# A change to a kernel

A Trainium2 kernel in raw Bass. Each change is traced through the code before it is run; then its result is given, and at the end why.

## The kernel

This version passes the check below. Parts that the changes do not touch are left out, as marked.

~~~python
from collections import namedtuple
from contextlib import ExitStack
import concourse.bass as bass
from concourse import mybir
ALU = mybir.AluOpType
ACT = mybir.ActivationFunctionType
AX_X = mybir.AxisListType.X
F32 = mybir.dt.float32
F32R = mybir.dt.float32r
F16 = mybir.dt.float16
I32 = mybir.dt.int32
U16 = mybir.dt.uint16
N = 625
NT = 5
NP = N // NT
NPC = NP + 1
NC = NT * NPC
BANK = 512
PART = (NC // 4 * 2 + 2, NC - NC // 4 * 2 - 2)
LEFT = BANK - PART[0]
TILES_LEFT = BANK - 3 * NPC
NODES_LEFT = BANK - 3 * NP
E = 10625
EP = 125
EC = E // EP
SLOT = 128
LOT = 6
UNIT = 3
# ... lines 29 to 40 left out
    def sem(name):
        made.append(nc.alloc_semaphore(f"{tag}_{name}"))
        return made[-1]
# ... lines 44 to 54 left out
def row_scales(v, then, dve, inverted, rooted, count, moments, stats, var, rstd, tmp, tiles):
    at = slice(tiles[0], tiles[-1] + 1)
# ... lines 57 to 112 left out
def layer_buffers(nc, tag, ctx, width, out_width, mean, relations):
    fc = width // 128
    made = {}
    def sb(name, shape, dt):
        made[name] = ctx.enter_context(nc.sbuf_tensor(f"{tag}_{name}", shape, dt))
# ... lines 118 to 133 left out
    made["ps_g"] = ctx.enter_context(nc.psum_tensor(f"{tag}_ps_g", [128, 2, 2 * BANK], F32))
# ... lines 135 to 138 left out
def layer(nc, block, sem, buffers, index, before, tag, h, parts, a, width, out_width, bias, w_rel, relations,
# ... lines 140 to 217 left out
    def _(act):
# ... lines 219 to 252 left out
        if norm:
            for i, group in enumerate(GROUPS):
                at = slice(group[0], group[-1] + 1)
# ... lines 256 to 265 left out
    def _(dve):
        v = nc.vector
        chain = [0]
        def then(ins):
            chain[0] += 1
            ins.then_inc(step, 1)
            dve.wait_ge(step, chain[0])
# ... lines 273 to 280 left out
        def take(s, first, last, relation=None):
            for d in range(NT):
                dve.wait_ge(o_summed, s * NT + d + 1)
                ps = ps_o[0:NP, d % 2, :, 0:half]
                to = (x if into_x else h)[:, d, 0:out_width].rearrange("p (a o) -> p a o", a=2)
# ... lines 286 to 316 left out
        def normalise_group(i, group):
            at = slice(group[0], group[-1] + 1)
# ... lines 319 to 376 left out
    def _(pe):
        t = nc.tensor
        def products(s):
            for d in range(NT):
# ... lines 381 to 384 left out
                for a_half in range(2):
                    cols = slice(a_half * half, (a_half + 1) * half)
                    for f in range(fc):
# ... lines 388 to 394 left out
                        mm = t.matmul(out, g_lo[:, f, rows], w_hi[:, f, cols], start=False, stop=(f == fc - 1))
# ... lines 396 to 398 left out
        def over_edges(s):
            for f in range(fc):
# ... lines 401 to 407 left out
                for k in range(NT):
                    if not mean and f == 0 and index > 0:
                        wait_rows(k)
                    for part, rows in enumerate((h_hi, h_lo)):
                        for p in range(2):
                            at, cols = (LEFT, slice(0, PART[0])) if p == 0 else (BANK, slice(PART[0], NC))
                            mm = t.matmul(ps_g[:, buf, at:at + PART[p]], rows[:, k, f * 128:(f + 1) * 128],
# ... lines 415 to 417 left out
        if root:
            for f in range(fc):
                if f >= 2:
                    pe.wait_ge(g_ready, f - 1)
                for d in range(NT):
                    if f == 0:
                        wait_rows(d)
                    at = TILES_LEFT + column(d)
                    mm = t.transpose(ps_g[:, f % 2, at:at + NP], h[:, d, f * 128:(f + 1) * 128], ident[0:NP, 0:NP])
                mm.then_inc(g_summed, 1)
            products(0)
        if mean:
            with pe.Fori(0, relations) as r:
                pe.wait_ge(a_ready, r + 2)
                if count_rows:
                    pe.wait_ge(g_ready, step_of(r) * fc)
                    for d in range(NT):
                        for k in range(NT):
                            mm = t.matmul(ps_g[0:NP, 1, 2 * d:2 * d + 2], a[:, k, column(d):column(d) + NP], ones[:],
# ... lines 437 to 445 left out
def prepare(nc, tag, types, units, src, dst, etype, x_dram, w_root, bias, w_first, x, h, ident, slot_dst, src_index,
# ... lines 447 to 450 left out
    tiles = UNIT * units
# ... lines 452 to 463 left out
    with ExitStack() as ctx:
        def sb(name, shape, dt):
            return ctx.enter_context(nc.sbuf_tensor(f"{tag}_{name}", shape, dt))
        sem = semaphores(nc, tag, ctx)
        raw = sb("raw", [EP, 3, EC], I32)
        key = sb("key", [EP, EC], F16)
        loads = sb("loads", [EP, 2, EC], F16)
        iota = sb("iota", [SLOT, tiles], F16)
# ... lines 472 to 494 left out
        node_iota = early[:, 6 * types * EC - NP * group:6 * types * EC].rearrange("p (s t) -> p s t", t=group)
# ... lines 496 to 499 left out
        ends = sb("ends", [types, 1], F32)
# ... lines 501 to 506 left out
        tile_of = sb("tile_of", [EP, EC], F16)
        slot_of = sb("slot_of", [EP, EC], F16)
        slot_iota = sb("slot_iota", [EP, SLOT, chunk], F16)
        tile_iota = sb("tile_iota", [EP, tiles, chunk], F16)
        is_slot = sb("is_slot", [EP, SLOT, chunk], F16)
        slot_flat = sb("at_slot", [SLOT, 2 * 2 * SLOT * chunk], F16)
        tile_flat = sb("is_tile", [SLOT, 2 * tiles * chunk], F16)
        at_slot = slot_flat[0:EP].rearrange("p (b i s c) -> p b i s c", b=2, i=2, c=chunk)
        is_tile = tile_flat[0:EP].rearrange("p (b t c) -> p b t c", b=2, c=chunk)
# ... lines 516 to 521 left out
        count = sb("count", [NP, NT, units], F16)
# ... lines 523 to 553 left out
        bank = ctx.enter_context(nc.psum_tensor(f"{tag}_ps", [SLOT, 8, BANK], F32))
# ... lines 555 to 578 left out
        consts_ready = sem("consts_ready")
# ... lines 580 to 582 left out
        iotas_ready = sem("iotas_ready")
# ... lines 584 to 635 left out
        def _(sp):
# ... lines 637 to 647 left out
            for at in halves():
                sp.dma_start(rows.rearrange("(k p) f -> p k f", p=NP)[at], h[at, :, 0:width]).then_inc(rows_stored, 16)
# ... lines 650 to 665 left out
        def _(pool):
            g = nc.gpsimd
            def count_up(to, pattern, base=0, channel=0):
                g.iota(to, pattern, base=base, channel_multiplier=channel,
                       allow_small_or_imprecise_dtypes=True).then_inc(consts_ready, 1)
            def keep(to, op, pattern, fill):
                g.affine_select(out=to, in_=to, compare_op=op, fill=fill, base=0, pattern=pattern, channel_multiplier=-1)\
                    .then_inc(consts_ready, 1)
            count_up(iota[:], [[1, tiles]])
            g.memset(ones[:], 1.0).then_inc(consts_ready, 1)
            g.memset(lower[:], 1.0).then_inc(consts_ready, 1)
            g.memset(earlier[:], 1.0).then_inc(consts_ready, 1)
            g.memset(diagonal[:], 0.0).then_inc(consts_ready, 1)
            g.memset(upto[:], 1.0).then_inc(consts_ready, 1)
            pool.wait_ge(consts_ready, 6)
# ... lines 681 to 684 left out
            g.memset(ident[:], 0.0).then_inc(consts_ready, 1)
            g.memset(ones_f[:], 1.0).then_inc(consts_ready, 1)
            g.memset(empty_rows[:], 0.0).then_inc(consts_ready, 1)
            g.memset(zeros[:], 0.0).then_inc(consts_ready, 1)
# ... lines 689 to 691 left out
            pool.wait_ge(consts_ready, 17)
# ... lines 693 to 701 left out
        def _(act):
# ... lines 703 to 705 left out
            act.wait_ge(consts_ready, 1)
            s.copy(key_iota, iota[0:EP, 0:types].unsqueeze(2).broadcast_to([EP, types, EC])).then_inc(key_iota_ready, 1)
            act.wait_ge(consts_ready, 10)
            s.copy(earlier_keys, earlier[:].unsqueeze(2).broadcast_to([EC, EC, types])).then_inc(earlier_ready, 1)
            s.copy(diagonal_keys, diagonal[:].unsqueeze(2).broadcast_to([types, types, EC])).then_inc(diagonal_ready, 1)
            s.copy(slot_iota[:], iota[0:EP, 0:SLOT].unsqueeze(2).broadcast_to([EP, SLOT, chunk])).then_inc(iotas_ready, 1)
            s.copy(tile_iota[:], iota[0:EP, :].unsqueeze(2).broadcast_to([EP, tiles, chunk])).then_inc(iotas_ready, 1)
            act.wait_ge(inverted, 1)
            s.activation(rstd[:], rstd[:], ACT.Sqrt).then_inc(rooted, 1)
            act.wait_ge(consts_ready, 18)
            s.copy(ident16[:], ident[:]).then_inc(iotas_ready, 1)
# ... lines 717 to 720 left out
            for f in range(fc):
                act.wait_ge(turned, f + 1)
                s.copy(root_g[:, f, 0:4 * NP], bank[:, 2 * (f % 2), 0:4 * NP])
                s.copy(root_g[:, f, 4 * NP:N], bank[:, 2 * (f % 2) + 1, 0:NP]).then_inc(root_g_ready, 1)
            s.copy(node_iota, iota[:, 1:NP + 1].unsqueeze(2).broadcast_to([SLOT, NP, group])).then_inc(node_iota_ready, 1)
            act.wait_ge(rows_stored, 32)
            def take(n):
                act.wait_ge(o_summed, n + 1)
                s.copy(h[:, n // 2, n % 2 * half:(n % 2 + 1) * half], bank[0:NP, 4 + n % 2, 0:half]).then_inc(o_taken, 1)
            take(0)
            mid = SLOT // 2
            s.copy(rank_iotas[:, 0:mid, :],
                   rank_iota[0:NP, 0:mid].unsqueeze(2).broadcast_to([NP, mid, part_units])).then_inc(rank_iota_ready, 1)
            take(1)
            s.copy(rank_iotas[:, mid:SLOT, :],
                   rank_iota[0:NP, mid:SLOT].unsqueeze(2).broadcast_to([NP, mid, part_units])).then_inc(rank_iota_ready, 1)
# ... lines 737 to 739 left out
            s.copy(node_number[:], node_col[:].unsqueeze(2).broadcast_to([NP, NT, units])).then_inc(rank_iota_ready, 1)
# ... lines 741 to 745 left out
            s.copy(count_rows[:, 4 * NP:N], bank[0:units, 1, 0:NP]).then_inc(count_rows_ready, 1)
# ... lines 747 to 753 left out
        def _(dve):
            v = nc.vector
            chain = [0]
            def then(ins):
                chain[0] += 1
                ins.then_inc(step, 1)
                dve.wait_ge(step, chain[0])
# ... lines 761 to 788 left out
            v.tensor_scalar(behind[:], iota[0:types, 0:units], ends[:, 0:1], None, ALU.is_ge).then_inc(behind_ready, 1)
# ... lines 790 to 807 left out
            def slots_of_chunk(n):
                at = slice(n * chunk, (n + 1) * chunk)
                if n == 0:
                    dve.wait_ge(iotas_ready, 2)
# ... lines 812 to 827 left out
            v.tensor_scalar(same_type[:], type_row[:], type_col[:], None, ALU.is_equal).then_inc(same_ready, 1)
# ... lines 829 to 846 left out
            for n in range(tiles // group):
                if n >= 2:
                    dve.wait_ge(nodes_used, n - 1)
                v.tensor_tensor(is_node[:, n % 2], node_iota,
                                node_of[:, n * group:(n + 1) * group].unsqueeze(1).broadcast_to([SLOT, NP, group]),
                                ALU.is_equal).then_inc(nodes_ready, 1)
# ... lines 853 to 855 left out
            v.tensor_copy(count[:], by_tile).then_inc(count_ready, 1)
# ... lines 857 to 864 left out
            def is_rank_of(i):
                k, at = i // 2, slice(i % 2 * part_units, (i % 2 + 1) * part_units)
# ... lines 867 to 898 left out
            for b in range(2):
                at, ps = rows_of(b, 0)
                ins = v.tensor_copy(row_list[:, at, :], ps)
            ins.then_inc(list_ready, 1)
            for b in range(2):
                at, ps = rows_of(b, 1)
                ins = v.tensor_copy(row_cnt[:, at, :], ps)
            then(ins)
            for b in range(2):
                at, ps = rows_of(b, 2)
# ... lines 909 to 922 left out
        def _(pe):
# ... lines 924 to 928 left out
            def turn(f):
# ... lines 930 to 933 left out
                for d in range(NT):
                    mm = t.transpose(ps_turned(f, d), h[:, d, f * 128:(f + 1) * 128], ident[0:NP, 0:NP])
                mm.then_inc(turned, 1)
            def root(n):
# ... lines 938 to 945 left out
                for f in range(fc):
                    mm = t.matmul(out, root_g[:, f, n // 2 * NP:(n // 2 + 1) * NP], root_w[:, f, cols],
                                  start=False, stop=(f == fc - 1))
                mm.then_inc(o_summed, 1)
            def slots(n):
                pe.wait_ge(chunk_ready, n + 1)
                for c in range(chunk):
                    for i in range(2):
                        mm = t.matmul(ps_slot[:, i, 0:tiles], at_slot[:, n % 2, i, :, c], is_tile[:, n % 2, :, c],
                                      start=(n == 0 and c == 0 and i == 0),
                                      stop=(n == EC // chunk - 1 and c == chunk - 1), skip_group_check=True)
                mm.then_inc(chunk_used, 1)
            def counts(n):
                pe.wait_ge(nodes_ready, n + 1)
                for i in range(group):
                    tile = n * group + i
                    u, j = tile // UNIT, tile % UNIT
                    mm = t.matmul(ps_count[:, NT * u:NT * (u + 1)], is_node[:, n % 2, :, i], in_tile[:, :, tile],
                                  start=(j == 0), stop=(j == UNIT - 1), skip_group_check=True)
                mm.then_inc(nodes_used, 1)
            def invert(i):
                pe.wait_ge(ranks_ready, i + 1)
                k = i // 2
                for n in range(part_units):
                    u = i % 2 * part_units + n
                    mm = t.matmul(ps_row(u), is_rank[:, i % 2, :, n], load[:, k, :, :, u],
                                  start=(k == 0 and u % per_row == 0), stop=(k == NT - 1 and u in (per_row - 1, units - 1)),
                                  skip_group_check=True)
                mm.then_inc(ranks_used, 1)
            pe.wait_ge(consts_ready, 10)
            pe.wait_ge(keys_ready, 1)
            for k in range(types):
                mm = t.matmul(ps_tile[:, k, :], is_key[:, k, :], ones[0:EP, 0:2], start=True, stop=True, skip_group_check=True)
            mm.then_inc(tiles_summed, 1)
# ... lines 980 to 1025 left out
            for k in range(NT):
                mm = t.matmul(ps_distinct, ones[0:NP, 0:1], present[:, k, :], start=(k == 0), stop=(k == NT - 1),
                              skip_group_check=True)
            mm.then_inc(nodes_ranked, 1)
            pe.wait_ge(count_ready, 1)
            pe.wait_ge(iotas_ready, 3)
            pe.wait_ge(root_g_ready, fc)
            for k in range(NT):
                mm = t.matmul(ps_count_rows(k), count[:, k, :], ident16[0:NP, 0:NP], start=True, stop=True,
                              skip_group_check=True)
            mm.then_inc(counts_turned, 1)
            root(5)
            pe.wait_ge(count_rows_ready, 1)
            for k in range(NT):
                mm = t.matmul(ps_whole[:, k, :], count_rows[:, k * NP:(k + 1) * NP], same_type[:], start=True, stop=True,
                              skip_group_check=True)
            mm.then_inc(whole_summed, 1)
# ... lines 1043 to 1051 left out
            t.transpose(ps_list[0:tiles - SLOT, 1, :], flat[:, SLOT:tiles], ident[:]).then_inc(list_turned, 1)
            root(8)
            root(9)
# ... lines 1055 to 1061 stand in the diff
    fc = width // 128
    half = width // 2
    keys = second.kinds * NT * 2
    tiles2 = LOTS * keys
    room = LOTS * SLOT
# ... lines 1067 to 1073 stand in the diff
        sem = semaphores(nc, tag, ctx)
        src_now = sb("src_now", [SLOT, UNIT], I32)
        row_now = sb("row_now", [SLOT, UNIT], I32)
# ... lines 1077 to 1085 left out
        bank = ctx.enter_context(nc.psum_tensor(f"{tag}_ps", [SLOT, 8, BANK], F32))
        ps_flat = bank[:].rearrange("p b c -> p (b c)")
        ps_y = [ps_flat[:, j * width:(j + 1) * width] for j in range(UNIT)]
        ps_g = bank[:, 5:7, :]
# ... lines 1090 to 1096 stand in the diff
        zero = sb("zero", [EP, 1], F32)
# ... lines 1098 to 1105 stand in the diff
        again = sb("again", [1, 1], F32)
        slot_src2 = sb("slot_src2", [SLOT, tiles2], F16)
        slot_dst2 = sb("slot_dst2", [SLOT, tiles2], F32)
        cnt_flat = sb("cnt", [NP, keys * HALF], U16)
        cnt = cnt_flat[:].rearrange("p (k c) -> p k c", c=HALF)
# ... lines 1111 to 1118 stand in the diff
        val = sb("val", [EP, 3, EC], F32)
        node_tile = sb("node_tile", [EP, 2, EC], F32)
# ... lines 1121 to 1123 left out
        before = sb("before", [EP, keys], F32)
# ... lines 1125 to 1130 left out
        emb_count, emb_dim = second.emb.shape
# ... lines 1132 to 1152 left out
        consts_ready = sem("consts_ready")
        counted = sem("counted")
# ... lines 1155 to 1160 stand in the diff
        key_counted = sem("key_counted")
        key_copied = sem("key_copied")
        adj_stored = sem("adj_stored")
        step = sem("step")
        pass_step = sem("pass_step")
# ... lines 1166 to 1172 stand in the diff
            return nc.s_assert_within(k, 0, keys - 1, skip_runtime_bounds_check_because="two keys for each of key_units units")
        def pass_number(p):
            return nc.s_assert_within(p, 1, passes_max - 1, skip_runtime_bounds_check_because="passes_max bounds their number")
        def column_group(n):
            return nc.s_assert_within(n, 0, list_units - 1, skip_runtime_bounds_check_because="list_units bounds their number")
        def count_passes(eng):
            return eng.value_load(passes[0:1, 0:1], min_val=2, max_val=passes_max)
        def columns_again(eng):
            return eng.value_load(passes[0:1, 1:2], min_val=1, max_val=list_units)
        def keys_again(eng):
            return eng.value_load(passes[0:1, 2:3], min_val=1, max_val=keys)
        def kinds_again(eng):
            return eng.value_load(passes[0:1, 3:4], min_val=1, max_val=second.kinds)
        def tiles_again(eng):
            return eng.value_load(passes[0:1, 4:5], min_val=1, max_val=2 * NT)
        def tile_number(a):
            return nc.s_assert_within(a, 0, 2 * NT - 1, skip_runtime_bounds_check_because="two halves for each of NT tiles")
        def has_third(eng, u):
            return eng.value_load(plan[0:1, 1, bass.ds(u, 1)], min_val=0, max_val=1)
        def if_third(eng, third, body):
# ... lines 1193 to 1198 left out
        def sums_in_bank(i, tiles):
            per = per_bank(tiles)
            to = bank[:, 3 + i - 2, :] if is_spare(i) else ps_g[:, i % 2, :]
# ... lines 1202 to 1207 left out
        def _(sp):
            def load(u, first):
# ... lines 1210 to 1212 left out
                sp.dma_start(list_now[:], targets[bass.ds(u, 1), :].broadcast_to([SLOT, UNIT_COLS])).then_inc(list_loaded, 16)
# ... lines 1214 to 1225 left out
            sp.dma_start(emb_rows[:], second.emb.unsqueeze(0).broadcast_to([NP, emb_count, emb_dim])).then_inc(types_loaded, 16)
# ... lines 1227 to 1230 left out
            with sp.Fori(1, count_passes(sp)) as n:
                p = pass_number(n)
                again_keys = keys_again(sp)
                with sp.Fori(0, kinds_again(sp)) as kind:
                    with sp.Fori(0, tiles_again(sp)) as m:
                        k = key_number(2 * NT * kind + m)
                        sp.wait_ge(key_copied, keys * p + k + 2)
                        sp.dma_start(halves[bass.ds(k, 1), :, :].rearrange("a p c -> p (a c)"),
                                     cnt[:, bass.ds(k, 1), :].rearrange("p a c -> p (a c)")).then_inc(adj_stored, 16)
# ... lines 1240 to 1242 left out
        def _(pool):
# ... lines 1244 to 1246 left out
            def gather(u, n):
                nc.gpsimd.tensor_copy(src_now[:], src_index[:, bass.ds(UNIT * u, UNIT)]).then_inc(index_ready, 1)
# ... lines 1249 to 1253 left out
            def scatter(u, n, third):
                nc.gpsimd.tensor_copy(row_now[:], row_index[:, bass.ds(UNIT * u, UNIT)]).then_inc(index_ready, 1)
# ... lines 1256 to 1270 left out
            def thirds_to(u):
                return pool.value_load(plan[0:1, 2, bass.ds(u, 1)], min_val=0, max_val=units)
            def iota(to, pattern):
                nc.gpsimd.iota(to, pattern, base=0, channel_multiplier=0,
                               allow_small_or_imprecise_dtypes=True).then_inc(consts_ready, 1)
            nc.gpsimd.nop().then_inc(y_free, 1)
            nc.gpsimd.nop().then_inc(index_ready, 1)
            iota(key_iota[:], [[1, keys]])
            nc.gpsimd.memset(zero[:], 0.0).then_inc(consts_ready, 1)
            nc.gpsimd.memset(ones[:], 1.0).then_inc(consts_ready, 1)
            nc.gpsimd.memset(lower[:], 1.0).then_inc(consts_ready, 1)
            pool.wait_ge(consts_ready, 4)
# ... lines 1283 to 1292 stand in the diff
            gather(2, 3)
            scatter(0, 4, has_third(pool, 0))
            rest = pool.value_load(plan[0:1, 3, 1:2], min_val=0, max_val=units - 4)
            with pool.Fori(0, rest) as n:
# ... lines 1297 to 1300 left out
                nc.gpsimd.nop().then_inc(y_free, 1)
                scatter(u + 1, 2 * u + 6, has_third(pool, u + 1))
            rest = pool.value_load(plan[0:1, 3, 1:2], min_val=0, max_val=units - 4)
            last = nc.s_assert_within(rest, 0, units - 4, skip_runtime_bounds_check_because="units - 1 bounds their number")
            for i in range(2):
                added(last + i, has_third(pool, last + i), thirds_to(last + i))
                nc.gpsimd.nop().then_inc(y_free, 1)
# ... lines 1308 to 1310 left out
        def _(act):
            nc.scalar.preload_act_table(ACT.Copy)
            def split_e(u, j):
                if not (isinstance(u, int) and u == 0):
                    act.wait_ge(gathered[j], 16 * u)
                nc.scalar.copy(e_hi[:, j, :], e_raw[:, j, :]).then_inc(e_hi_ready, 1)
            def split_w(u, f):
                act.wait_ge(w_loaded[f], 16 * u + 16)
                nc.scalar.copy(w_hi[:, f, :], w_raw[:, f, :]).then_inc(w_hi_ready, 1)
            def copy_key(k):
                act.wait_ge(key_counted, k + 3)
                nc.scalar.copy(cnt[:, bass.ds(k, 1), :].rearrange("p a c -> p (a c)"), ps_b[0:NP, 0:HALF])\
                    .then_inc(key_copied, 1)
            def one_unit(u, key_pair=None, more=True):
                third = has_third(act, u)
                def split_g(tiles):
                    per = per_bank(tiles)
                    for f in range(0, fc, per):
                        act.wait_ge(g_summed, fc * u + f + per)
                        nc.scalar.copy(g_hi[:, f:f + per, 0:tiles * SLOT], sums_in_bank(f // per, tiles)).then_inc(g_hi_ready, per)
                        if f == 0:
                            split_w(u, fc - 1)
                if_third(act, third, split_g)
                if more:
                    for j in range(UNIT):
                        split_e(u + 1, j)
                for f in range(fc - 1 if more else 0):
                    act.wait_ge(w_used, fc * u + f + 1)
                    split_w(u + 1, f)
                    if f >= fc - 3 and key_pair is not None:
                        copy_key(key_number(2 * key_pair + f - (fc - 3)))
                def take_y(tiles):
                    act.wait_ge(w_used, fc * u + fc)
                    act.wait_ge(y_free, u + 1)
                    for j in range(tiles):
                        ins = nc.scalar.activation(y[:, j, :], ps_y[j], ACT.Copy,
                                                   scale=row_inv[:, bass.ds(UNIT * u + j, 1)])
                    ins.then_inc(y_ready, 2)
                if_third(act, third, take_y)
            for j in range(UNIT):
                split_e(0, j)
            for f in range(fc - 1):
# ... lines 1353 to 1365 stand in the diff
        def _(dve):
            v = nc.vector
            chain = [0]
            def then(ins):
# ... lines 1370 to 1376 stand in the diff
                for j in range(2, NT):
                    then(v.scalar_tensor_tensor(node_tile[:], val[:, 0:2, :], float(j * NP), node_tile[:],
                                                ALU.is_ge, ALU.add))
                then(v.scalar_tensor_tensor(loads[:, 0, :], node_tile[:, 0, :], float(-NP), val[:, 0, :], ALU.mult, ALU.add))
# ... lines 1381 to 1397 stand in the diff
                then(v.tensor_scalar(passes[:, 0:1], passes[:, 0:1], 2, None, ALU.max))
                then(v.tensor_scalar(again[:], most[:], float(room), None, ALU.is_gt))
                then(v.tensor_scalar(passes[:, 1:2], again[:], float(list_units - 1), 1.0, ALU.mult, ALU.add))
                for i, most_keys in ((2, keys), (3, second.kinds), (4, 2 * NT)):
                    then(v.tensor_scalar(passes[:, i:i + 1], again[:], float(most_keys - 1), 1.0, ALU.mult, ALU.add))
                then(v.tensor_scalar(before[:], ps_b[0:EP, 256:256 + keys], 1.0, None, ALU.subtract))
                then(v.tensor_tensor(before[:, 1:keys], before[:, 1:keys], ends[:, 0:keys - 1], ALU.subtract))
                for k in range(keys):
# ... lines 1406 to 1411 stand in the diff
                    then(v.tensor_tensor(place[:, 0:low * EC], place[:, 0:low * EC], place[:, (left - low) * EC:left * EC],
                                         ALU.add))
# ... lines 1414 to 1420 stand in the diff
                then(v.tensor_scalar(lo_i[:], pos_i[:], SLOT - 1, None, ALU.bitwise_and))
                then(v.tensor_copy(hi[:], hi_i[:]))
# ... lines 1423 to 1429 stand in the diff
                for t in range(emb_count):
                    ins = v.tensor_scalar(is_type[:, t, :], type_f[:], float(t), None, ALU.is_equal)
                then(ins)
                for t in range(emb_count):
                    for k in range(NT):
                        to = second.h[:, k, width:width + emb_dim]
                        if t == 0:
                            ins = v.tensor_scalar(to, emb_rows[:, t, :], is_type[:, t, k:k + 1], None, ALU.mult)
# ... lines 1438 to 1454 stand in the diff
                v.tensor_scalar(slot_dst2[:], ps_b[:, tiles2:2 * tiles2], 1.0, None, ALU.subtract).then_inc(lists_taken, 1)
                dve.wait_ge(lists_taken, 2 * p + 2)
                dve.sem_inc(waited, 1)
            def key_onehots(k, b, before=0):
                dve.wait_ge(key_counted, k + before + 1)
                at = slot_src2[:, bass.ds(LOTS * k, LOTS)]
                v.tensor_tensor(is_src[:, b], node_iotas[:], at.unsqueeze(1).broadcast_to([SLOT, NP, LOTS]), ALU.is_equal)
                for j in range(LOTS):
                    ins = v.tensor_scalar(is_dst[:, b, j, :], node_iota[:], slot_dst2[:, bass.ds(LOTS * k + j, 1)], None,
                                          ALU.is_equal)
                ins.then_inc(onehots_ready, 1)
            def make_pick(u):
                dve.wait_ge(list_loaded, 16 * u + 16)
                for j in range(UNIT):
                    ins = v.tensor_scalar(pick[:, j, :], list_now[:], slot_dst[:, bass.ds(UNIT * u + j, 1)], None,
                                          ALU.is_equal)
                ins.then_inc(picked, 1)
            def split_e(u, j):
                dve.wait_ge(e_hi_ready, UNIT * u + j + 1)
                v.tensor_tensor(e_lo[:, j, :], e_raw[:, j, :], e_hi[:, j, :].bitcast(F32), ALU.subtract)\
# ... lines 1475 to 1479 left out
            def one_unit(u, beside=None, more=True):
                third = has_third(dve, u)
                def split_g(tiles):
                    per = per_bank(tiles)
                    for f in range(0, fc, per):
                        dve.wait_ge(g_hi_ready, fc * u + f + per)
                        at = slice(0, tiles * SLOT)
                        v.tensor_tensor(g_lo[:, f:f + per, at], sums_in_bank(f // per, tiles),
                                        g_hi[:, f:f + per, at].bitcast(F32), ALU.subtract).then_inc(g_ready, per)
                        if f == 0:
                            split_w(u, fc - 1)
                if_third(dve, third, split_g)
                if not more:
                    return
                make_pick(u + 1)
                for j in range(UNIT):
                    split_e(u + 1, j)
                if beside is not None:
                    beside()
# ... lines 1499 to 1520 stand in the diff
            flat = adj_all[:].rearrange("p k c -> p (k c)")
            by_type = cnt.rearrange("p (t a) c -> p t (a c)", t=second.kinds)
# ... lines 1523 to 1530 left out
            with dve.Fori(1, count_passes(dve)) as n:
# ... lines 1532 to 1536 left out
                    dve.wait_ge(pass_step, PASS_STEPS * p - PASS_STEPS + done[0])
                then_again(v.tensor_scalar(rank[:], rank[:], float(room), None, ALU.subtract))
                tiles_of_edges(then_again)
# ... lines 1540 to 1546 stand in the diff
                again_keys = keys_again(dve)
                with dve.Fori(0, kinds_again(dve)) as kind:
                    with dve.Fori(0, tiles_again(dve)) as n:
                        k = key_number(2 * NT * kind + n)
                        key_onehots(k, 0, keys * p)
                        dve.wait_ge(key_counted, keys * p + k + 3)
                        for whole, i in ((half_rows, tile_number(n)), (cnt, k)):
                            at = whole[:, bass.ds(i, 1), :].rearrange("p a c -> p (a c)")
                            ins = v.tensor_tensor(at, at, ps_b[0:NP, 0:HALF], ALU.add)
                        ins.then_inc(key_copied, 1)
                dve.wait_ge(key_copied, keys * p + again_keys + 1)
                dve.sem_inc(waited, 1)
# ... lines 1559 to 1568 stand in the diff
                pe.wait_ge(key_copied, k + before + 1)
                pe.wait_ge(onehots_ready, k + before + 1)
                for j in range(LOTS):
                    mm = t.matmul(ps_b[0:NP, 0:HALF], is_src[:, b, :, j], is_dst[:, b, j, :],
                                  start=(j == 0), stop=(j == LOTS - 1), skip_group_check=True)
                mm.then_inc(key_counted, 1)
            def close_lists():
                t.matmul(ps_b[:, 0:2], zeros[:], zeros[:, 0:2], start=False, stop=True, skip_group_check=True)\
                    .then_inc(lists_summed, 1)
            def one_unit(u, key_pair=None):
                third = has_third(pe, u)
                def sums_and_products(tiles):
                    cols = tiles * SLOT
                    pe.wait_ge(picked, u + 1)
                    pe.wait_ge(e_ready, UNIT * u + UNIT)
                    per = per_bank(tiles)
                    for f in range(fc):
                        i = f // per
                        if f % per == 0 and is_spare(i):
                            pe.wait_ge(y_ready, 2 * u + 2)
                        elif f % per == 0:
                            pe.wait_ge(g_ready, fc * u + max(i - 3, 0) * per + 2)
                        sums = sums_in_bank(f // per, tiles)[:, f % per, :]
                        for j in range(UNIT):
                            for part, e in enumerate((e_hi, e_lo)):
                                mm = t.matmul(sums, e[:, j, f * 128:(f + 1) * 128], pick[:, j, 0:cols],
                                              start=(j == 0 and part == 0), stop=(j == UNIT - 1 and part == 1))
                        if f % per == per - 1:
                            mm.then_inc(g_summed, per)
                    pe.wait_ge(y_ready, 2 * u + 2)
                    for f in range(fc):
                        if f >= fc - 2 and key_pair is not None:
                            count_key(key_number(2 * key_pair + f - (fc - 2)), f - (fc - 2))
                        pe.wait_ge(g_ready, fc * u + (max(f, 3) if tiles > 2 else f) + 3)
                        pe.wait_ge(w_ready, fc * u + f + 1)
                        for j in range(tiles):
                            at = slice(j * SLOT, (j + 1) * SLOT)
                            for g, w in ((g_hi, w_hi), (g_hi, w_lo), (g_lo, w_hi)):
                                for o0, o1 in (((0, 512), (512, width)) if j % 2 == 0 else ((0, 256), (256, width))):
                                    opens = (j * width + o0) % BANK == 0
                                    mm = t.matmul(ps_y[j][:, o0:o1], g[:, f, at], w[:, f, o0:o1],
                                                  start=(f == 0 and opens and g is g_hi and w is w_hi),
# ... lines 1611 to 1637 stand in the diff
                        count_key(key_number(2 * NT * kind + n), 0, keys * p)
def gnn_kernel(nc, d, out):
    dim = d["x"].shape[1]
    wide = dim + d["L2_gnn_node_emb"].shape[1]
    types0 = d["L0_gnn_W_rel"].shape[0]
    types2 = d["L2_gnn_w_rel1"].shape[0]
    units = slots_of(types0, UNIT) // UNIT
# ... lines 1645 to 1648 left out
    with ExitStack() as ctx:
        x = ctx.enter_context(nc.sbuf_tensor("x_rows", [NP, NT, dim], F32))
        h = ctx.enter_context(nc.sbuf_tensor("h_rows", [NP, NT, wide], F32))
        ident = ctx.enter_context(nc.sbuf_tensor("ident", [128, 128], F32))
        adj_all = ctx.enter_context(nc.sbuf_tensor("adj_all", [NP, NT, NC], U16))
        dinv = ctx.enter_context(nc.sbuf_tensor("dinv", [NP, NT], F32))
        with ExitStack() as part:
            def sb(name, shape, dt):
                return part.enter_context(nc.sbuf_tensor(name, shape, dt))
# ... lines 1658 to 1661 left out
            plan = sb("s0_plan", [1, 4, units], I32)
            e_raw = sb("e_raw", [SLOT, UNIT, dim], F32)
# ... lines 1664 to 1670 left out
        parts = [ctx.enter_context(nc.sbuf_tensor(f"h_{part}", [NP, NT, wide], F32R)) for part in ("hi", "lo")]
        a = ctx.enter_context(nc.sbuf_tensor("a", [NP, NT, NC], F32R))
        sem = semaphores(nc, "layers", ctx)
# ... lines 1674 to 1677 left out
        before = (rows_split, None, 0)
        index = 0
        def next_layer(*args, **how):
            nonlocal before, index
            before = layer(nc, block, sem, buffers, index, before, *args, **how)
# ... lines 1683 to 1714 left out
~~~

## The check

Each version is built for the chip and then run in the instruction-level simulator with its race detector on. The run must end, and the outputs must be finite and agree with the reference within bounds. A version can fail by a data race, a semaphore race, a deadlock, NaN or inf, wrong values, a read of memory that it has not written, or a refusal by the build. The simulator fills memory that was never written with NaN and refuses most reads of bytes that still belong to an earlier tile.

## Change 1, to the kernel above

~~~diff
--- before.py
+++ after.py
@@ -1055,7 +1055,8 @@
 HALF = NC // 2
 LOTS = 4
 PASS_STEPS = 9
-COLUMNS = 5
+COLUMNS = 17
+LEAD = 4
 Background = namedtuple("Background", "src dst etype kinds adj adj_all ident h node_types emb")
 def add_means(nc, tag, units, w_rel, rows, sums, plan, src_index, slot_dst, row_index, row_inv, targets, e_raw, w_raw, second):
     width = rows.shape[1]
@@ -1067,7 +1068,8 @@
     passes_max = (E + room - 1) // room
     list_units = EC // COLUMNS
     key_units = keys // 2
-    assert EC % COLUMNS == 0 and list_units + key_units <= w_rel.shape[0] and 2 * tiles2 <= 256
+    lead_units = LEAD + list_units
+    assert EC % COLUMNS == 0 and lead_units + key_units < w_rel.shape[0] and 2 * tiles2 <= 256
     with ExitStack() as ctx:
         def sb(name, shape, dt):
             return ctx.enter_context(nc.sbuf_tensor(f"{tag}_{name}", shape, dt))
@@ -1090,7 +1092,7 @@
         ps_b = bank[:, 7, :]
         key_iota = sb("key_iota", [EP, keys], F32)
         slot_iota = sb("slot_iota", [EP, SLOT, COLUMNS], F16)
-        tile_iota = sb("tile_iota", [EP, tiles2], F16)
+        tile_iota = sb("tile_iota", [EP, tiles2, COLUMNS], F16)
         node_iota = sb("node_iota", [SLOT, HALF], F16)
         node_iotas = sb("node_iotas", [SLOT, NP, LOTS], F16)
         zeros = sb("zeros", [SLOT, SLOT], F16)
@@ -1098,8 +1100,10 @@
         ones = sb("ones", [EP, EP], F16)
         lower = sb("lower", [EP, EP], F16)
         hi = sb("hi", [EP, EC], F32)
+        tile_of = sb("tile_of", [EP, EC], F16)
         slot_of = sb("slot_of", [EP, EC], F16)
         loads = sb("loads", [EP, 2, EC], F32)
+        values = sb("values", [EP, 2, EC], F16)
         rank = sb("rank", [EP, EC], F32)
         over = sb("over", [EP, EC], F32)
         passes = sb("passes", [1, 5], I32)
@@ -1111,8 +1115,13 @@
         place = cnt_flat[:, 0:2 * keys * EC].bitcast(F32)
         is_key = cnt_flat[:, 2 * keys * EC:3 * keys * EC].bitcast(F16).rearrange("p (k c) -> p k c", c=EC)
         running = place.rearrange("p (k c) -> p k c", c=EC)
-        is_slot = sb("is_slot", [EP, SLOT, COLUMNS], F16)
-        is_tile = sb("is_tile", [EP, COLUMNS, 2, tiles2], F16)
+        def column_rows(slots, tiles):
+            return (slots[0:EP, 0:SLOT * COLUMNS].rearrange("p (s c) -> p s c", c=COLUMNS),
+                    tiles[0:EP, 0:2 * tiles2 * COLUMNS].rearrange("p (a t c) -> p a t c", a=2, c=COLUMNS))
+        first_rows = cnt_flat[:].bitcast(F16)
+        first_rows = column_rows(first_rows[:, 2 * tiles2 * COLUMNS:], first_rows)
+        again_slot = sb("again_slot", [EP, SLOT * COLUMNS], F16)
+        again_rows = column_rows(again_slot[:], e_raw[:].rearrange("p j f -> p (j f)").bitcast(F16))
         is_src = sb("is_src", [SLOT, 2, NP, LOTS], F16)
         is_dst = sb("is_dst", [SLOT, 2, LOTS, HALF], F16)
         raw = sb("raw", [EP, 3, EC], I32)
@@ -1155,6 +1164,8 @@
         summed = sem("summed")
         columns_ready = sem("columns_ready")
         columns_used = sem("columns_used")
+        base_ready = sem("base_ready")
+        iotas_ready = sem("iotas_ready")
         lists_summed = sem("lists_summed")
         lists_taken = sem("lists_taken")
         onehots_ready = sem("onehots_ready")
@@ -1166,7 +1177,7 @@
         def count(eng):
             return eng.value_load(plan[0:1, 3, 0:1], min_val=1, max_val=units - 1)
         def last_unit(eng):
-            return eng.value_load(plan[0:1, 3, 2:3], min_val=list_units + key_units + 1, max_val=units - 2)
+            return eng.value_load(plan[0:1, 3, 2:3], min_val=lead_units + key_units + 1, max_val=units - 2)
         def unit(u):
             return nc.s_assert_within(u, 0, units - 2, skip_runtime_bounds_check_because="units - 1 bounds their number")
         def key_number(k):
@@ -1283,10 +1294,7 @@
             nc.gpsimd.affine_select(out=lower[:], in_=lower[:], compare_op=ALU.is_gt, fill=0.0, base=0,
                                     pattern=[[1, EP]], channel_multiplier=-1).then_inc(consts_ready, 1)
             nc.gpsimd.memset(zeros[:], 0.0).then_inc(consts_ready, 1)
-            iota(slot_iota[:], [[1, SLOT], [0, COLUMNS]])
-            iota(tile_iota[:], [[1, tiles2]])
             iota(node_iota[:], [[1, HALF]])
-            iota(node_iotas[:], [[1, NP], [0, LOTS]])
             pool.wait_ge(e_ready, UNIT)
             gather(1, 2)
             pool.wait_ge(e_ready, 2 * UNIT)
@@ -1353,13 +1361,20 @@
                 split_w(0, f)
             nc.scalar.nop().then_inc(y_ready, 2)
             nc.scalar.nop().then_inc(key_copied, 1)
-            with act.Fori(0, list_units) as n:
+            with act.Fori(0, LEAD) as n:
+                one_unit(unit(n))
+            act.wait_ge(consts_ready, 7)
+            for to, count_to, times in ((slot_iota, SLOT, COLUMNS), (tile_iota, tiles2, COLUMNS), (node_iotas, NP, LOTS)):
+                at = to.shape[0]
+                nc.scalar.copy(to[:], node_iota[0:at, 0:count_to].unsqueeze(2).broadcast_to([at, count_to, times]))\
+                    .then_inc(iotas_ready, 1)
+            with act.Fori(LEAD, lead_units) as n:
                 one_unit(unit(n))
             with act.Fori(0, key_units) as n:
-                one_unit(unit(n + list_units), n)
+                one_unit(unit(n + lead_units), n)
             act.wait_ge(key_copied, keys + 1)
             nc.scalar.dma_start(second.adj.rearrange("k a p c -> p (k a) c"), cnt).then_inc(adj_stored, 16)
-            with act.Fori(list_units + key_units, last_unit(act)) as n:
+            with act.Fori(lead_units + key_units, last_unit(act)) as n:
                 one_unit(unit(n))
             one_unit(unit(last_unit(act)), more=False)
         @block.vector
@@ -1370,7 +1385,8 @@
                 chain[0] += 1
                 ins.then_inc(step, 1)
                 dve.wait_ge(step, chain[0])
-            def positions():
+            ends = running[:, :, EC - 1]
+            def keys_of_edges():
                 dve.wait_ge(edges_loaded, 48)
                 then(v.tensor_copy(val[:], raw[:]))
                 then(v.tensor_scalar(node_tile[:], val[:, 0:2, :], float(NP), None, ALU.is_ge))
@@ -1381,17 +1397,18 @@
                 then(v.tensor_tensor(loads[:, 1, :], node_tile[:, 1, :], val[:, 1, :], ALU.add))
                 then(v.tensor_scalar(upper[:], loads[:, 1, :], float(HALF), None, ALU.is_ge))
                 then(v.scalar_tensor_tensor(loads[:, 1, :], upper[:], float(-HALF), loads[:, 1, :], ALU.mult, ALU.add))
-                then(v.tensor_scalar(loads[:], loads[:], 1.0, None, ALU.add))
+                then(v.tensor_scalar(values[:], loads[:], 1.0, None, ALU.add))
                 then(v.scalar_tensor_tensor(key[:], val[:, 2, :], float(NT), node_tile[:, 0, :], ALU.mult, ALU.add))
                 then(v.scalar_tensor_tensor(key[:], key[:], 2.0, upper[:], ALU.mult, ALU.add))
                 dve.wait_ge(consts_ready, 5)
                 then(v.tensor_tensor(is_key, key_iota[:].unsqueeze(2).broadcast_to([EP, keys, EC]),
                                      key[:].unsqueeze(1).broadcast_to([EP, keys, EC]), ALU.is_equal))
+            def running_counts():
                 then(v.tensor_tensor_scan(place, is_key.rearrange("p k c -> p (k c)"),
                                           zero[:].broadcast_to([EP, keys * EC]), 0.0, ALU.add, ALU.add))
-                ends = running[:, :, EC - 1]
                 then(v.tensor_copy(part_cnt[:, 0:1], ends[:, 0:1]))
                 v.tensor_tensor(part_cnt[:, 1:keys], ends[:, 1:keys], ends[:, 0:keys - 1], ALU.subtract).then_inc(counted, 1)
+            def places_by_key():
                 dve.wait_ge(summed, 1)
                 then(v.tensor_reduce(most[:], ps_b[0:1, 256 + keys:256 + 2 * keys], AX_X, ALU.max))
                 then(v.tensor_scalar(passes[:, 0:1], most[:], 1.0 / room, (room - 1) / (2 * room), ALU.mult, ALU.add))
@@ -1406,6 +1423,7 @@
                     ins = v.scalar_tensor_tensor(running[:, k, :], running[:, k, :], before[:, k:k + 1], is_key[:, k, :],
                                                  ALU.add, ALU.mult)
                 then(ins)
+            def places():
                 left = keys
                 while left > 1:
                     low = left // 2
@@ -1414,7 +1432,7 @@
                     left -= low
                 then(v.tensor_copy(rank[:], place[:, 0:EC]))
                 tiles_of_edges(then)
-                dve.wait_ge(consts_ready, 10)
+                embeddings()
             def tiles_of_edges(then):
                 then(v.tensor_copy(pos_i[:], rank[:]))
                 then(v.tensor_scalar(hi_i[:], pos_i[:], 7, None, ALU.logical_shift_right))
@@ -1423,7 +1441,7 @@
                 then(v.tensor_copy(slot_of[:], lo_i[:]))
                 then(v.tensor_scalar(over[:], hi[:], float(LOTS), float(tiles2), ALU.is_ge, ALU.mult))
                 then(v.scalar_tensor_tensor(over[:], key[:], float(LOTS), over[:], ALU.mult, ALU.add))
-                then(v.tensor_tensor(hi[:], hi[:], over[:], ALU.add))
+                then(v.scalar_tensor_tensor(tile_of[:], hi[:], 1024.0, over[:], ALU.min, ALU.add))
             def embeddings():
                 dve.wait_ge(types_loaded, 32)
                 then(v.tensor_copy(type_f[:], type_i[:]))
@@ -1438,17 +1456,22 @@
                         else:
                             ins = v.scalar_tensor_tensor(to, emb_rows[:, t, :], is_type[:, t, k:k + 1], to, ALU.mult, ALU.add)
                     then(ins)
-            def columns(n, before=0):
+            def columns(n, before=0, where=first_rows):
+                is_slot, is_tile = where
                 dve.wait_ge(columns_used, n + before + 1)
                 at = bass.ds(COLUMNS * n, COLUMNS)
-                v.tensor_tensor(is_slot[:], slot_iota[:], slot_of[:, at].unsqueeze(1).broadcast_to([EP, SLOT, COLUMNS]),
+                v.tensor_tensor(is_tile[:, 0], tile_iota[:], tile_of[:, at].unsqueeze(1).broadcast_to([EP, tiles2, COLUMNS]),
+                                ALU.is_equal).then_inc(base_ready, 1)
+                v.tensor_tensor(is_slot, slot_iota[:], slot_of[:, at].unsqueeze(1).broadcast_to([EP, SLOT, COLUMNS]),
                                 ALU.is_equal)
-                for c in range(COLUMNS):
-                    col = bass.ds(COLUMNS * n + c, 1)
-                    for i in range(2):
-                        ins = v.tensor_scalar(is_tile[:, c, i, :], tile_iota[:], hi[:, col], loads[:, i, col],
-                                              ALU.is_equal, ALU.mult)
-                ins.then_inc(columns_ready, 1)
+                dve.wait_ge(base_ready, 2 * n + 2 * before + 1)
+                v.tensor_tensor(is_tile[:, 1], is_tile[:, 0],
+                                values[:, 1, at].unsqueeze(1).broadcast_to([EP, tiles2, COLUMNS]), ALU.mult)\
+                    .then_inc(base_ready, 1)
+                dve.wait_ge(base_ready, 2 * n + 2 * before + 2)
+                v.tensor_tensor(is_tile[:, 0], is_tile[:, 0],
+                                values[:, 0, at].unsqueeze(1).broadcast_to([EP, tiles2, COLUMNS]), ALU.mult)\
+                    .then_inc(columns_ready, 1)
             def take_lists(p):
                 dve.wait_ge(lists_summed, p + 1)
                 v.tensor_scalar(slot_src2[:], ps_b[:, 0:tiles2], 1.0, None, ALU.subtract).then_inc(lists_taken, 1)
@@ -1499,22 +1522,23 @@
                 for f in range(fc - 1):
                     split_w(u + 1, f)
             v.engine_nop().then_inc(g_ready, 2)
-            positions()
-            embeddings()
             make_pick(0)
             for j in range(UNIT):
                 split_e(0, j)
             for f in range(fc - 1):
                 split_w(0, f)
+            for n, beside in enumerate((keys_of_edges, running_counts, places_by_key, places)):
+                one_unit(n, beside)
+            dve.wait_ge(iotas_ready, 3)
             with dve.Fori(0, list_units) as n:
-                one_unit(unit(n), lambda: columns(n))
+                one_unit(unit(n + LEAD), lambda: columns(n))
             take_lists(0)
             with dve.Fori(0, key_units) as n:
                 def pair():
                     for b in range(2):
                         key_onehots(key_number(2 * n + b), b)
-                one_unit(unit(n + list_units), pair)
-            with dve.Fori(list_units + key_units, last_unit(dve)) as n:
+                one_unit(unit(n + lead_units), pair)
+            with dve.Fori(lead_units + key_units, last_unit(dve)) as n:
                 one_unit(unit(n))
             one_unit(unit(last_unit(dve)), more=False)
             adj_all = second.adj_all
@@ -1540,7 +1564,7 @@
                 assert done[0] == PASS_STEPS
                 dve.sem_inc(waited, 1)
                 with dve.Fori(0, columns_again(dve)) as n:
-                    columns(column_group(n), list_units * p)
+                    columns(column_group(n), list_units * p, again_rows)
                 take_lists(p)
                 dve.wait_ge(adj_stored, 16 * keys * p - 16 * keys + 16)
                 dve.sem_inc(waited, 1)
@@ -1559,10 +1583,11 @@
         @block.tensor
         def _(pe):
             t = nc.tensor
-            def columns(n, before=0):
+            def columns(n, before=0, where=first_rows):
+                is_slot, is_tile = where
                 pe.wait_ge(columns_ready, n + before + 1)
                 for c in range(COLUMNS):
-                    mm = t.matmul(ps_b[:, 0:2 * tiles2], is_slot[:, :, c], is_tile[:, c, :, :].rearrange("p a t -> p (a t)"),
+                    mm = t.matmul(ps_b[:, 0:2 * tiles2], is_slot[:, :, c], is_tile[:, :, :, c],
                                   start=False, stop=False, skip_group_check=True)
                 mm.then_inc(columns_used, 1)
             def count_key(k, b, before=0):
@@ -1611,27 +1636,31 @@
                                                   stop=(f == fc - 1 and g is g_lo), skip_group_check=True)
                         mm.then_inc(w_used, 1)
                 if_third(pe, third, sums_and_products)
+            t.nop().then_inc(columns_used, 1)
+            t.nop().then_inc(key_counted, 2)
+            with pe.Fori(0, 2) as n:
+                one_unit(unit(n))
             pe.wait_ge(consts_ready, 6)
             pe.wait_ge(counted, 1)
             t.matmul(ps_b[0:EP, 256:256 + keys], lower[:], part_cnt[:], start=True, stop=True, skip_group_check=True)
             t.matmul(ps_b[0:EP, 256 + keys:256 + 2 * keys], ones[:], part_cnt[:], start=False, stop=True,
                      skip_group_check=True).then_inc(summed, 1)
-            t.nop().then_inc(columns_used, 1)
-            t.nop().then_inc(key_counted, 2)
+            with pe.Fori(2, LEAD) as n:
+                one_unit(unit(n))
             with pe.Fori(0, list_units) as n:
-                one_unit(unit(n))
+                one_unit(unit(n + LEAD))
                 columns(n)
             close_lists()
             with pe.Fori(0, key_units) as n:
-                one_unit(unit(n + list_units), n)
-            with pe.Fori(list_units + key_units, count(pe)) as n:
+                one_unit(unit(n + lead_units), n)
+            with pe.Fori(lead_units + key_units, count(pe)) as n:
                 one_unit(unit(n))
             with pe.Fori(1, count_passes(pe)) as n:
                 p = pass_number(n)
                 pe.wait_ge(key_copied, keys * p + 1)
                 t.matmul(ps_b[:, 0:2], zeros[:], zeros[:, 0:2], start=True, stop=False, skip_group_check=True)
                 with pe.Fori(0, columns_again(pe)) as n:
-                    columns(column_group(n), list_units * p)
+                    columns(column_group(n), list_units * p, again_rows)
                 close_lists()
                 with pe.Fori(0, kinds_again(pe)) as kind:
                     with pe.Fori(0, tiles_again(pe)) as n:
~~~

### Trace

1. Hunks in order.
 - Constants: `COLUMNS` 5 to 17, new `LEAD = 4`.
 - Bounds: `lead_units = LEAD + list_units`, and the assert becomes strict.
 - Buffers: `tile_iota` gains a column axis; `tile_of`, `values` and `again_slot` are new; `is_slot` and `is_tile` become views of `cnt_flat` (first pass) or of `again_slot` and `e_raw` (later passes).
 - Semaphores: `base_ready` and `iotas_ready` are new.
 - Pool: three iotas go. ACT: three copies make those constants between two unit loops.
 - DVE: `positions` is split into four functions that run beside units 0 to 3; `columns` is rewritten with three-dimensional operations.
 - PE: nops move up, two units run before the count matmuls, two after, and the list loop is offset by `LEAD`.

2. Trips. `EC` = 85, and 85 / 17 = 5, so `list_units` = 5 and `lead_units` = 9. Units 0..3 lead, 4..8 carry lists, and keys start at 9. ACT, DVE and PE all use 9 as the key base. The old lists took 17 units, so `last_unit` has a lower minimum than before.

3. Do the views fit in `cnt_flat`? With K keys a row holds 315K halfwords. `is_tile` takes 2*4K*17 = 136K and `is_slot` takes 128*17 = 2176. K = 20 gives 2720 + 2176 = 4896 of 6300, and K = 30 gives 6256 of 9450. K = 10 would not fit, but the value of `second.kinds` is left out. The partitions are `0:EP`, 125 of `NP` = 125. In `e_raw`, K = 20 needs 2720 halfwords against 3*dim*2, which holds for dim of at least 454. The value of dim is not printed, though `ps_y` splits such as `(512, width)` imply a width above 512.

4. Are `place` and `is_key` dead when the views are written? `then(v.tensor_copy(rank[:], place[:, 0:EC]))` is their last reader, and `then` waits for it. It runs beside unit 3, while `columns(0)` runs beside unit 4 on the same engine. Later passes start from `rank` and `key`, not from `place` or `is_key`.

5. Can ACT overwrite the views through `cnt` too early? `copy_key` waits `key_counted >= k + 3`. Two of those counts come from the nop, and the next comes from `count_key` on PE, issued after all `columns` and `close_lists`. The Trainium skill's tensor-engine page says matmuls complete in program order, so every PE read of the views is finished. The DVE writes precede those reads through `columns_ready`.

6. Later passes write `e_raw`. Its former users are the gather DMAs, ACT's `e_hi` copy and DVE's `e_lo`. DVE's `split_e` waits `e_hi_ready`, which follows ACT's wait on `gathered[j]`, so after the last unit DVE has seen the first two; its own `e_lo` is covered through `e_ready`, PE's `g_summed`, ACT's `g_hi_ready` and DVE's wait for that in `split_g`. The Pool loop body is partly left out; gathers past the last unit cannot be ruled on from print. The PE reads are guarded by `columns_ready` and `columns_used` with `list_units * p`.

7. `columns` by hand, p = 0. At n = 0 `columns_used >= 1` is met by the PE nop. Mask to `is_tile[:, 0]` makes `base_ready` 1; the wait is for 1. The product into `is_tile[:, 1]` makes 2; the wait is for 2. The third operation rewrites `is_tile[:, 0]` in place, so both the read-after-write and the write-after-read have a wait. At n = 2 the waits are 5 and 6; at n = 4 they are 9 and 10. In pass 1, n = 0 waits 2*5 + 1 = 11, after exactly 10 increments. If `columns_again` is 1, there is only that one trip and `passes` is 2. If it is 5, pass 2 starts at 21 after 20. Only DVE increments this semaphore.

8. `is_slot` has no increment of its own. It is issued between the mask and the first product; `columns_ready` comes from an operation two places later on the strict FIFO of VectorE, after a wait on an intervening operation's completion. The pipeline flush described by the Trainium skill's Vector page keeps each operation behind the previous one, so `is_slot` has landed.

9. Values. `values` holds at most 315 and is exact in fp16. `tile_of` is min(hi, 1024) + over. An edge outside the window has hi of at least 4, or a huge value after a negative rank is shifted, so `over` contains `tiles2` and the sum is past every column. The maximum is about 1024 + 2*`tiles2`, below 2048, hence exact. A valid edge gives 4*key + hi as before. The replacement keeps one instruction, so `PASS_STEPS` = 9 still counts.

10. Constants. Pool's increments are key_iota, zero, ones, lower, select, zeros, node_iota: 7. ACT waits 7. `node_iota` has 315 entries on 128 partitions, covering 128, 4K and 125, with the same values as the old iotas. DVE waits `iotas_ready >= 3` before the list loop, which also orders `node_iota` and replaces the removed wait for 10. PE waits 6 for `zeros`.

11. Cycle check. DVE unit 0 releases `g_ready`, then picks and `e_lo` for unit 1, runs `keys_of_edges`, then `split_w(1, ..)`. PE completes units 0 and 1; unit 1 needs DVE's unit 1 `split_g`, which precedes `running_counts`. PE then waits `counted`, which DVE raises beside unit 1 without needing PE's unit 2. DVE's following `split_w(2, ..)` needs ACT, which needs `w_used` of unit 1, already raised. PE raises `summed`, then runs unit 2. DVE's unit 2 `split_g` needs those sums; `places_by_key` follows and finds `summed` at 1. Unit 3 has no new PE wait. No cycle appears. DVE now passes Python integers to `one_unit`; `bass.ds(0, 1)` with an integer is already used by `has_third(pool, 0)`. The DVE `split_w` body is left out.

12. PSUM. Three widths occupy the low banks, `ps_g` is 5 and 6, and `ps_b` is 7, so the leading units do not touch the counts. The `start=True` count matmul still precedes the list matmuls and clears the whole bank's bits; columns `0:2 * tiles2` then overwrite once and accumulate. DVE's reads of bank 7 beside unit 2 finish before `columns_ready` releases PE.

13. Operands. `is_tile[:, :, :, c]` has 2 by `tiles2` elements at step 17, matching the output's count; `invert` likewise passes `load[:, k, :, :, u]`. The DVE operations have two fp16 SBUF inputs, both from partition 0. `embeddings` is defined before it is called and waits `types_loaded`; of `h` it writes only columns from `width` on.

14. Space. With K = 20 the growth is 3072 + 2560 + 4352 + 510 - 2880 = 7614 bytes per partition. The total cannot be formed.

15. Weighing. No printed line yields a race, a cycle or a wrong count. The residual risks are the space total, hidden aliases and the key count. The riskiest new access is the `cnt_flat` view over the place buffers, closed by `then(v.tensor_copy(rank[:], place[:, 0:EC]))` and by `key_counted`. The forecast is that the version passes.

Verdict before the run: it passes the check (chance of passing: 78 in 100).

### Result

The version passed the check. It also gave the right result on a Trainium2 chip.

## Why change 1 passed

A near version produced NaN or inf:

~~~text
NonfiniteError: l0_means_tile_of has 255000 nonfinite elements, 100%
~~~

From that version to this one:

~~~diff
--- before.py
+++ after.py
@@ -1442,5 +1442,5 @@
                 then(v.tensor_scalar(over[:], hi[:], float(LOTS), float(tiles2), ALU.is_ge, ALU.mult))
                 then(v.scalar_tensor_tensor(over[:], key[:], float(LOTS), over[:], ALU.mult, ALU.add))
-                then(v.tensor_tensor(tile_of[:], hi[:], over[:], ALU.add))
+                then(v.scalar_tensor_tensor(tile_of[:], hi[:], 1024.0, over[:], ALU.min, ALU.add))
             def embeddings():
                 dve.wait_ge(types_loaded, 32)
~~~

The easiest place to break is the new fp16 `tile_of`. The result `hi` + `over` used to go back into fp32 `hi`. At least two passes always run, because `passes[:, 0:1]` is raised to 2, and each later pass takes `float(room)`, 512, from `rank`.

An edge already placed then has a negative rank. `ALU.logical_shift_right` by 7 turns that into a number near 2^25, about 33.5 million. That is harmless in fp32 but far above fp16's maximum of 65504.

The near version stored `hi[:] + over[:]` straight into `tile_of`, and the message names `tile_of` at 100%. The likely reading is a second pass in which every edge was already placed. The 255000 elements are 24 times 10625.

The passing line takes `ALU.min` with 1024.0 first. Such an edge also has `hi` of at least `LOTS`, so `over` holds `tiles2` plus 4 times the key. The sum is at most 1024 + 256 = 1280, exact in fp16 and past every column, so it matches nothing. A valid edge has `hi` below 4 and is unchanged. The deciding rule, range before a narrowing store, comes from the code's dtypes and the message.

The trace in hindsight. The forecast was right. Step 9 decided it: it noticed the huge value from a shifted negative rank and bounded the clamped sum below 2048, without naming fp16 overflow as what the clamp prevents.

Step 8 is false in "The pipeline flush described by the Trainium skill's Vector page keeps each operation behind the previous one". That page calls the flush a start-to-start gap, not a data-visibility fence. What holds there is the strict FIFO and the completed wait on the product issued after `is_slot`.

Step 15 named the `cnt_flat` view as riskiest; the near run points to `tile_of`. Steps 3, 6, 11 and 14 leaned on unprinted sizes or lines. The pass settles the space and fit doubts for the built shapes.

To carry over. When an intermediate moves from fp32 to fp16, bound the values of the entries meant to match nothing, in every pass. A logical shift of a negative integer makes them huge, so check for a clamp before the store.
